# A change to a kernel

A Trainium2 kernel in Tile for eight cores. Each change is traced through the code before it is run; then its result is given, and at the end why.

## The inputs

From the reference program:

~~~python
kernel_name = 'mk_adaln_ffn_d2_seqx_r8_b6a31a'
~~~

The reference program's inputs, by name, type and shape, before any split over the cores:

~~~text
x: bfloat16 [8, 128, 128]
cond_1024: bfloat16 [8, 128]
L0_cond_Wx: bfloat16 [128, 128]
L0_cond_Wh: bfloat16 [128, 128]
L0_cond_b: bfloat16 [128]
L0_ffn_Wg: bfloat16 [16, 128]
L0_ffn_W1: bfloat16 [16, 128, 128]
L0_ffn_b1: bfloat16 [16, 128]
L0_ffn_W2: bfloat16 [16, 128, 128]
L0_ffn_b2: bfloat16 [16, 128]
L0_ffn_W3: bfloat16 [16, 128, 128]
L0_ffn_b3: bfloat16 [16, 128]
L1_cond_weight: bfloat16 [128, 128]
L1_ffn_W1: bfloat16 [512, 128]
L1_ffn_b1: bfloat16 [512]
L1_ffn_W2: bfloat16 [128, 512]
L1_ffn_b2: bfloat16 [128]
~~~

## The kernel

This version passes the check below.

~~~python
import concourse.bass as bass
import concourse.tile as tile
from concourse import mybir
from concourse.masks import make_identity
BF = mybir.dt.bfloat16
F16 = mybir.dt.float16
F32 = mybir.dt.float32
I16 = mybir.dt.int16
I32 = mybir.dt.int32
ACTF = mybir.ActivationFunctionType
ALU = mybir.AluOpType
AX = mybir.AxisListType
ET = mybir.EngineType
T = 128
D = 128
E = 16
H = 512
NCH = 4
CW = T // NCH
NA = 5
NP = 15
NI = 12
KL = NP + NI
KM = 21
TOL_LAST = 2.0 ** -12
TOL_MOE = 2.0 ** -9
def input_shard_spec():
    allc = ("core_a", "core_b", "hbm")
    return {"x": (allc, None, None), "cond_1024": (allc, None)}
def kernel(tc, ins, outs):
    nc = tc.nc
    sb = tc.tile_pool(name="sb", bufs=1)
    ps = tc.tile_pool(name="ps", bufs=1, space=bass.MemoryType.PSUM)
    with sb as sb, ps as ps:
        with tc.manual_schedule(engines={ET.PE, ET.Activation, ET.DVE, ET.SP, ET.Pool}):
            Kernel(tc, nc, ins, outs[0], sb, ps).run()
class Kernel:
    def __init__(self, tc, nc, ins, out, sb, ps):
        self.tc, self.nc, self.ins, self.out, self.sb, self.ps = tc, nc, ins, out, sb, ps
        self.bg = []
        self.npe = 0
        self.fbank = None
        self.credit = dict(PE=0.0, ACT=0.0, DVE=0.0)
    def bank(self, i, shape, dt, name):
        return self.ps.tile(shape, dt, tag=f"b{i}", name=name)
    def t(self, shape, dt, name):
        return self.sb.tile(shape, dt, name=name, tag=name.rstrip("_"))
    def add(self, eng, cost, fn):
        self.bg.append((eng, cost, fn))
    def gap(self, n):
        self.bg.extend([("GAP", 0, None)] * n)
    def slot(self, pe=0.0, act=0.0, dve=0.0):
        c = self.credit
        for e, v in (("PE", pe), ("ACT", act), ("DVE", dve)):
            c[e] = min(c[e] + v, 250.0 if e != "PE" else 110.0)
        while self.bg:
            eng, cost, fn = self.bg[0]
            if eng == "GAP":
                self.bg.pop(0)
                return
            if eng != "POOL":
                if c[eng] <= 0:
                    return
                c[eng] -= cost
            self.bg.pop(0)
            self.npe += eng == "PE"
            fn()
    def fill(self, q, n=128):
        if self.fbank is not None:
            self.nc.tensor.matmul(self.fbank[:, 0:n], lhsT=self.ident[:], rhs=self.onesb[:, 0:n], start=True, stop=True)
            return
        self.nc.tensor.matmul(self.B[q][:, 0:4, :], lhsT=self.onesb[:], rhs=self.zer[:].rearrange("p (a b) -> p a b", b=CW), start=False, stop=True, skip_group_check=True)
    def flush(self):
        while self.bg:
            eng, cost, fn = self.bg.pop(0)
            if fn is not None:
                fn()
    def run(self):
        nc = self.nc
        self.loads()
        self.recur()
        self.check()
        self.moe(True)
        self.tail(True)
        with self.tc.If(self.okv < 2 * D):
            self.redo()
        self.gather()
    def loads(self):
        nc, ins, t = self.nc, self.ins, self.t
        sync, act, gp = nc.sync, nc.scalar, nc.gpsimd
        self.xn = t([T, D], BF, "xn")
        sync.dma_start(out=self.xn[:], in_=ins["x"][0])
        self.brow = t([1, D], BF, "brow")
        act.dma_start(out=self.brow[:], in_=ins["L0_cond_b"].rearrange("(o d) -> o d", o=1))
        self.wx = t([D, D], BF, "wx")
        sync.dma_start(out=self.wx[:], in_=ins["L0_cond_Wx"][:, :])
        self.wh = t([D, D], BF, "wh")
        act.dma_start(out=self.wh[:], in_=ins["L0_cond_Wh"][:, :])
        act.preload_act_table_set("silu_and_others")
        self.ident = t([128, 128], BF, "ident")
        make_identity(nc, self.ident[:])
        self.condc = t([D, 1], BF, "condc")
        gp.dma_start(out=self.condc[:], in_=ins["cond_1024"].rearrange("o d -> d o"))
        self.zer = t([128, 128], BF, "zer")
        nc.vector.memset(self.zer[:], 0.0)
        self.ones1 = t([1, 128], BF, "ones1")
        nc.vector.memset(self.ones1[:], 1.0)
        self.hb = [t([D, T + 1], F16, f"hb{i}") for i in range(2)]
        self.dl = [t([D, T + 1], F16, f"dl{i}") for i in range(4)]
        for a in self.hb + self.dl:
            nc.vector.memset(a[:, 0:1], 0.0)
        self.onesb = t([128, 128], BF, "onesb")
        nc.vector.memset(self.onesb[:], 1.0)
        self.g12 = t([T, 12], F32, "g12")
        gp.memset(self.g12[:], 1e30)
        self.m20 = t([T, 20], F32, "m20")
        gp.memset(self.m20[:], 1e30)
        self.gg = t([T, H + 2], F32, "gg")
        gp.memset(self.gg[:, H:H + 2], 1e-5)
        self.v1T = t([128, H], BF, "v1T")
        sync.dma_start_transpose(out=self.v1T[:], in_=ins["L1_ffn_W1"][:, :])
        self.cw = t([D, D], BF, "cw")
        gp.dma_start(out=self.cw[:], in_=ins["L1_cond_weight"][:, :])
        self.v2n = t([D, H], BF, "v2n")
        gp.dma_start(out=self.v2n[:], in_=ins["L1_ffn_W2"][:, :])
        self.b1n = t([128, 128], BF, "b1n")
        gp.memset(self.b1n[:], 0.0)
        gp.dma_start(out=self.b1n[0:E, :], in_=ins["L0_ffn_b1"][:, :])
        self.b3n = t([128, 128], BF, "b3n")
        gp.memset(self.b3n[:], 0.0)
        gp.dma_start(out=self.b3n[0:E, :], in_=ins["L0_ffn_b3"][:, :])
        self.b2n = t([E, 128], BF, "b2n")
        gp.dma_start(out=self.b2n[:], in_=ins["L0_ffn_b2"][:, :])
        self.c1b = t([128, H], BF, "c1b")
        gp.dma_start(out=self.c1b[:], in_=ins["L1_ffn_b1"].rearrange("(o h) -> o h", o=1).broadcast_to([128, H]))
        self.c2b = t([128, D], BF, "c2b")
        gp.dma_start(out=self.c2b[:], in_=ins["L1_ffn_b2"].rearrange("(o h) -> o h", o=1).broadcast_to([128, D]))
        self.w1T = t([128, E, 128], BF, "w1T")
        self.w3T = t([128, E, 128], BF, "w3T")
        self.w2T = t([128, E, 128], BF, "w2T")
        self.wgT = t([D, E], BF, "wgT")
        for dst, nm in ((self.w1T, "L0_ffn_W1"), (self.w3T, "L0_ffn_W3"), (self.w2T, "L0_ffn_W2")):
            sync.dma_start_transpose(out=dst[:].rearrange("p e b -> p (e b)"), in_=ins[nm].rearrange("e a b -> (e a) b"))
        sync.dma_start_transpose(out=self.wgT[:], in_=ins["L0_ffn_Wg"][:, :])
    def recur(self):
        nc, t, bank = self.nc, self.t, self.bank
        wx, wh = self.wx, self.wh
        self.xT = xT = t([D, T], BF, "xT")
        whn = t([D, D], BF, "whn")
        NB = NP - NA + 2
        NS = NA - 1
        B = self.B = [bank(4 + q, [D, 16, CW], F32, f"jb{q}") for q in range(NCH)]
        for q in range(NCH):
            nc.tensor.matmul(B[q][:], lhsT=self.zer[:], rhs=self.zer[:, 0:CW].unsqueeze(1).broadcast_to([128, 16, CW]), start=True, stop=True)
        xTp = bank(0, [D, T], BF, "xTp")
        nc.tensor.transpose(out=xTp[:], in_=self.xn[:], identity=self.ident[:])
        nc.vector.tensor_copy(out=xT[:], in_=xTp[:])
        xw = B[3][:, 12:16, :].rearrange("p a b -> p (a b)")
        A = [bank(q, [D, NS, CW], F32, f"ja{q}") for q in range(NCH)]
        nc.tensor.matmul(xw, lhsT=self.brow[:], rhs=self.ones1[:], start=False, stop=True, skip_group_check=True)
        for q in (1, 2, 3, 0):
            nc.tensor.matmul(A[q][:], lhsT=self.brow[:], rhs=self.ones1[:, 0:NS * CW], start=True, stop=False)
        nc.tensor.matmul(xw, lhsT=wx[:], rhs=xT[:], start=False, stop=True, skip_group_check=True)
        for q in range(NCH):
            rhs = xT[:, q * CW:(q + 1) * CW].unsqueeze(1).broadcast_to([D, NS, CW])
            nc.tensor.matmul(A[q][:], lhsT=wx[:], rhs=rhs, start=False, stop=True)
        nc.tensor.matmul(A[0][:, :, 0], lhsT=wh[:], rhs=self.condc[:].broadcast_to([D, NS]), start=False, stop=True, skip_group_check=True)
        for q in range(NCH):
            nc.scalar.activation(out=self.hb[1][:, q * CW + 1:(q + 1) * CW + 1], in_=xw[:, q * CW:(q + 1) * CW], func=ACTF.Tanh)
        for q in range(NCH):
            nc.vector.tensor_copy(out=B[q][:, 0:NB, :], in_=xw[:, q * CW:(q + 1) * CW].unsqueeze(1).broadcast_to([D, NB, CW]))
        nc.vector.tensor_scalar(out=whn[:], in0=wh[:], scalar1=-1.0, scalar2=None, op0=ALU.mult)
        self.prep()
        hb, dl = self.hb, self.dl
        for k in range(2, NP + 1):
            if k == NA + 1:
                self.fbank = bank(3, [128, 128], F32, "fbank")
            src, dst = hb[(k - 1) % 2], hb[k % 2]
            for q in range(NCH):
                pt, s = (A[q], k - 2) if k <= NA else (B[q], k - 1 - NA)
                if k == NA + 1 and q == 0:
                    nc.tensor.matmul(B[0][:, 0:NB, 0], lhsT=wh[:], rhs=self.condc[:].broadcast_to([D, NB]), start=False, stop=True, skip_group_check=True)
                if k > 1:
                    nc.tensor.matmul(pt[:, s, :], lhsT=wh[:], rhs=src[:, q * CW:(q + 1) * CW], start=False, stop=True, skip_group_check=True)
                nc.scalar.activation(out=dst[:, q * CW + 1:(q + 1) * CW + 1], in_=pt[:, s, :], func=ACTF.Tanh)
                if k > NA:
                    n = self.npe
                    self.slot(pe=90, act=35, dve=119)
                    if self.npe == n:
                        self.fill(q, 96)
        H0 = hb[NP % 2]
        self.H0 = H0
        self.hm = t([D, T], F16, "hm")
        t32 = [[t([D, CW], F32, f"t32_{i}{q}") for q in range(NCH)] for i in range(2)]
        self.experts(True)
        for k in range(NP + 1, KL + 1):
            j = k - NP - 1
            for q in range(NCH):
                z = B[q][:, NB - 2 + j % 2, :]
                if j < 2:
                    nc.tensor.matmul(z, lhsT=wh[:], rhs=H0[:, q * CW:(q + 1) * CW], start=False, stop=True, skip_group_check=True)
                elif j > 2:
                    nc.tensor.matmul(z, lhsT=whn[:], rhs=dl[(k - 3) % 4][:, q * CW:(q + 1) * CW], start=False, stop=True, skip_group_check=True)
                if j > 0:
                    nc.tensor.matmul(z, lhsT=wh[:], rhs=dl[(k - 1) % 4][:, q * CW:(q + 1) * CW], start=False, stop=True, skip_group_check=True)
                tt = t32[k % 2][q]
                nc.scalar.activation(out=tt[:], in_=z, func=ACTF.Tanh)
                nc.vector.tensor_tensor(out=dl[k % 4][:, q * CW + 1:(q + 1) * CW + 1], in0=tt[:], in1=H0[:, q * CW + 1:(q + 1) * CW + 1], op=ALU.subtract)
                if k == KM and q == NCH - 1:
                    nc.gpsimd.tensor_tensor(out=self.hm[:], in0=H0[:, 1:T + 1], in1=dl[k % 4][:, 1:T + 1], op=ALU.add)
                    self.gap(7)
                    self.experts(False)
                if j >= 1:
                    n = self.npe
                    self.slot(pe=120, act=85, dve=70)
                    if self.npe == n:
                        self.fill((q + 1) % NCH)
        self.dK, self.dP = dl[KL % 4], dl[(KL - 1) % 4]
    def check(self):
        gp, t = self.nc.gpsimd, self.t
        H0, dK = self.H0[:, 1:T + 1], self.dK[:, 1:T + 1]
        c1 = t([D, T], F32, "c1")
        c2 = t([D, T], F32, "c2")
        self.ok = t([D, 2, T], BF, "ok")
        gp.tensor_tensor(out=c1[:], in0=dK, in1=self.dP[:, 1:T + 1], op=ALU.subtract)
        gp.tensor_tensor(out=c2[:], in0=self.hm[:], in1=H0, op=ALU.subtract)
        gp.tensor_tensor(out=c2[:], in0=c2[:], in1=dK, op=ALU.subtract)
        for i, (c, tol) in enumerate(((c1, TOL_LAST), (c2, TOL_MOE))):
            gp.tensor_tensor(out=c[:], in0=c[:], in1=c[:], op=ALU.mult)
            gp.tensor_scalar(out=self.ok[:, i, :], in0=c[:], scalar1=tol * tol, scalar2=None, op0=ALU.is_le)
    def redo(self):
        nc, t, bank = self.nc, self.t, self.bank
        H0, dK = self.H0, self.dK
        f32 = t([D, T], F32, "f32")
        def base():
            z = bank(0, [D, T], F32, "zf")
            nc.tensor.matmul(z[:], lhsT=self.brow[:], rhs=self.ones1[:], start=True, stop=False)
            nc.tensor.matmul(z[:], lhsT=self.wx[:], rhs=self.xT[:], start=False, stop=False)
            nc.tensor.matmul(z[:], lhsT=self.wh[:], rhs=H0[:, 0:T], start=False, stop=True)
            nc.tensor.matmul(z[:, 0:1], lhsT=self.wh[:], rhs=self.condc[:], start=False, stop=True, skip_group_check=True)
            return z
        with self.tc.For_i(0, T):
            z = base()
            nc.scalar.activation(out=H0[:, 1:T + 1], in_=z[:], func=ACTF.Tanh)
        nc.vector.memset(dK[:], 0.0)
        with self.tc.For_i(0, T):
            z = base()
            nc.tensor.matmul(z[:], lhsT=self.wh[:], rhs=dK[:, 0:T], start=False, stop=True, skip_group_check=True)
            nc.scalar.activation(out=f32[:], in_=z[:], func=ACTF.Tanh)
            nc.vector.tensor_tensor(out=dK[:, 1:T + 1], in0=f32[:], in1=H0[:, 1:T + 1], op=ALU.subtract)
        nc.vector.tensor_tensor(out=self.hm[:], in0=H0[:, 1:T + 1], in1=dK[:, 1:T + 1], op=ALU.add)
        self.moe(False)
        self.tail(False)
    def prep(self):
        nc, t, bank = self.nc, self.t, self.bank
        scale = 1.0 / (128.0 ** 0.5)
        ys = t([D, 1], F32, "ys")
        pr = t([D, D], F32, "pr")
        prs = t([D, D], BF, "prs")
        self.cwm = t([D, D], BF, "cwm")
        nc.gpsimd.tensor_scalar(out=ys[:], in0=self.condc[:], scalar1=scale, scalar2=None, op0=ALU.mult)
        nc.gpsimd.tensor_scalar(out=pr[:], in0=self.cw[:], scalar1=ys[:], scalar2=None, op0=ALU.mult)
        nc.gpsimd.tensor_tensor(out=prs[:], in0=pr[:], in1=pr[:], op=ALU.mult)
        dps = [None, None]
        dc = t([D, 1], F32, "dc")
        dp = t([D, 1], F32, "dp")
        mh = t([D, 1], F32, "mh")
        nc.gpsimd.memset(mh[:], -0.5)
        dh = t([D, 1], BF, "dh")
        dhf = t([D, 1], F32, "dhf")
        dlo = t([D, 1], F32, "dlo")
        dgh = t([D, D], BF, "dgh")
        dgl = t([D, D], BF, "dgl")
        def dmm():
            dps[0] = bank(0, [D, 1], F32, "dps")
            nc.tensor.matmul(dps[0][:], lhsT=prs[:], rhs=self.onesb[:, 0:1], start=True, stop=True)
        def dbc():
            dps[1] = bank(0, [D, D], F32, "dpb")
            nc.tensor.matmul(dps[1][:], lhsT=self.onesb[:], rhs=dgh[:], start=True, stop=False)
        def dbc2():
            nc.tensor.matmul(dps[1][:], lhsT=self.onesb[:], rhs=dgl[:], start=False, stop=True)
        def dpow():
            nc.vector.tensor_scalar(out=dc[:], in0=dps[0][:], scalar1=1e-8, scalar2=None, op0=ALU.add)
            nc.gpsimd.tensor_tensor(out=dp[:], in0=dc[:], in1=mh[:], op=ALU.pow)
            nc.gpsimd.tensor_copy(out=dh[:], in_=dp[:])
            nc.gpsimd.tensor_copy(out=dhf[:], in_=dh[:])
            nc.gpsimd.tensor_tensor(out=dlo[:], in0=dp[:], in1=dhf[:], op=ALU.subtract)
            nc.gpsimd.tensor_scalar(out=dgh[:], in0=self.ident[:], scalar1=dhf[:], scalar2=None, op0=ALU.mult)
            nc.gpsimd.tensor_scalar(out=dgl[:], in0=self.ident[:], scalar1=dlo[:], scalar2=None, op0=ALU.mult)
        v = nc.vector
        srcs = (self.v1T[:], self.v2n[:])
        asum = t([128, 2], F32, "asum")
        hl = t([128, 4], BF, "hl")
        tmp = t([128, 2], F32, "tmp")
        self.ws = t([128, 2], F32, "ws")
        rw = t([128, 2], F32, "rw")
        wi = t([128, 2, H], I16, "wi")
        mp = [None]
        for i in range(2):
            self.add("DVE", 600, lambda i=i: v.tensor_reduce(out=asum[:, i:i + 1], in_=srcs[i], axis=AX.X, op=ALU.add, apply_absolute_value=True))
        self.add("DVE", 70, lambda: v.tensor_copy(out=hl[:, 0:2], in_=asum[:]))
        self.add("DVE", 70, lambda: v.tensor_tensor(out=hl[:, 2:4], in0=asum[:], in1=hl[:, 0:2], op=ALU.subtract))
        self.gap(7)
        def mm():
            mp[0] = bank(1, [128, 4], F32, "mp")
            nc.tensor.matmul(mp[0][:], lhsT=self.onesb[:], rhs=hl[:], start=True, stop=True)
        self.add("PE", 30, mm)
        self.add("PE", 30, dmm)
        self.gap(2)
        self.add("DVE", 70, lambda: v.tensor_reduce(out=tmp[:], in_=mp[0][:].rearrange("p (a b) -> p b a", b=2), axis=AX.X, op=ALU.add))
        self.add("DVE", 70, lambda: v.tensor_scalar(out=self.ws[:], in0=tmp[:], scalar1=1.0 / 65536.0, scalar2=1e-5, op0=ALU.mult, op1=ALU.max))
        self.add("DVE", 70, lambda: v.reciprocal(out=rw[:], in_=self.ws[:]))
        self.add("DVE", 70, dpow)
        for i in (1, 0):
            self.add("DVE", 200, lambda i=i: v.tensor_scalar(out=wi[:, i, 0:256], in0=srcs[i][:, 0:256], scalar1=rw[:, i:i + 1], scalar2=None, op0=ALU.mult))
            self.add("DVE", 200, lambda i=i: v.tensor_scalar(out=wi[:, i, 256:512], in0=srcs[i][:, 256:512], scalar1=rw[:, i:i + 1], scalar2=None, op0=ALU.mult))
            for h in range(2):
                self.add("DVE", 135, lambda i=i, h=h: v.tensor_scalar(out=srcs[i][:, h * 256:h * 256 + 256], in0=wi[:, i, h * 256:h * 256 + 256], scalar1=1.0, scalar2=-1.0, op0=ALU.min, op1=ALU.max))
        self.v2T = t([128, 4, D], BF, "v2T")
        vp = [None]
        for r in range(4):
            def tr(r=r):
                if r == 0:
                    vp[0] = bank(1, [128, 4, D], BF, "v2p")
                nc.tensor.transpose(out=vp[0][:, r, :], in_=self.v2n[:, r * 128:(r + 1) * 128], identity=self.ident[:])
            self.add("PE", 107, tr)
        for r in range(2):
            self.add("DVE", 200, lambda r=r: v.tensor_copy(out=self.v2T[:, 2 * r:2 * r + 2, :], in_=vp[0][:, 2 * r:2 * r + 2, :]))
        self.gap(10)
        self.add("PE", 107, dbc)
        self.add("PE", 107, dbc2)
        self.gap(3)
        self.add("DVE", 260, lambda: v.scalar_tensor_tensor(out=self.cwm[:], in0=dps[1][:], scalar=ys[:], in1=self.cw[:], op0=ALU.mult, op1=ALU.mult))
    def up(self, g, bk):
        nc = self.nc
        u = [None, None]
        self.u[g] = u
        pres, mms = [], []
        for i, (bn, w) in enumerate(((self.b1n, self.w1T), (self.b3n, self.w3T))):
            for j in range(4):
                def pre(i=i, j=j, bn=bn):
                    if j == 0:
                        if bk[i] == 3:
                            self.fbank = None
                        u[i] = self.bank(bk[i], [128, 4, T], F32, f"u{i}_{g}")
                    nc.tensor.matmul(u[i][:, j, :], lhsT=bn[:], rhs=self.ident[:, 4 * g + j:4 * g + j + 1].broadcast_to([128, T]), start=(j == 0), stop=True, skip_group_check=True)
                pres.append(pre)
                def mm(i=i, j=j, w=w):
                    nc.tensor.matmul(u[i][:, j, :], lhsT=w[:, 4 * g + j, :], rhs=self.hm[:], start=False, stop=True, skip_group_check=True)
                mms.append(mm)
        return pres, mms
    def experts(self, first):
        if first:
            self.u = [None] * 4
            self.mm01 = []
            for g in range(2):
                pres, mms = self.up(g, (2 * g, 2 * g + 1))
                self.mm01 += mms
                for f in pres:
                    self.add("PE", 75, f)
        else:
            for f in self.mm01:
                self.add("PE", 75, f)
    def moe(self, first):
        nc, t, bank = self.nc, self.t, self.bank
        v, a = nc.vector, nc.scalar
        g12, m20 = self.g12, self.m20
        if first:
            self.flush()
        else:
            for g in range(2):
                for fs in self.up(g, (2 * g, 2 * g + 1)):
                    for f in fs:
                        f()
        scp = bank(6, [T, E], F32, "scp")
        nc.tensor.matmul(scp[:], lhsT=self.H0[:, 1:T + 1], rhs=self.wgT[:], start=True, stop=False)
        nc.tensor.matmul(scp[:], lhsT=self.dK[:, 1:T + 1], rhs=self.wgT[:], start=False, stop=True)
        a1 = [t([128, 4, T], BF, f"a1_{g}") for g in range(4)]
        a2 = [t([128, 4, T], BF, f"a2_{g}") for g in range(4)]
        y = [None] * 4
        ident = self.ident
        def silu(g):
            a.activation(out=a1[g][:], in_=self.u[g][0][:], func=ACTF.Silu)
        def mul(g, j, n=1):
            v.tensor_tensor(out=a2[g][:, j:j + n, :], in0=self.u[g][1][:, j:j + n, :], in1=a1[g][:, j:j + n, :], op=ALU.mult)
        def down(g, bk):
            y[g] = bank(bk, [T, 4, D], F32, f"y_{g}")
            for j in range(4):
                nc.tensor.matmul(y[g][:, j, :], lhsT=a2[g][:, j, :], rhs=self.w2T[:, 4 * g + j, :], start=(j == 0), stop=True, skip_group_check=True)
        silu(0)
        p2, m2 = self.up(2, (4, 5))
        p3, m3 = self.up(3, (7, 6))
        for f in p2[:4] + m2[:4] + p2[4:] + m2[4:] + p3[:4] + m3[:4]:
            f()
        v.tensor_reduce(out=g12[:, 0:4], in_=scp[:].rearrange("p (g k) -> p g k", k=4), axis=AX.X, op=ALU.max)
        xg = t([T, E], F32, "xg")
        v.tensor_scalar(out=xg[:], in0=scp[:], scalar1=1e-20, scalar2=None, op0=ALU.add)
        sg = t([T, E], F32, "sg")
        a.activation(out=sg[:], in_=xg[:], func=ACTF.Silu)
        silu(1)
        g8 = t([T, 8], F32, "g8")
        v.max(out=g8[:], in_=g12[:, 0:10])
        rx = t([T, E], F32, "rx")
        v.reciprocal(out=rx[:], in_=xg[:])
        gr = t([T, 10], F32, "gr")
        v.match_replace(out=gr[:], in_to_replace=g8[:], in_values=g12[:, 0:10], imm_value=2e30)
        mul(0, 0)
        v.scalar_tensor_tensor(out=m20[:, 0:16].rearrange("p (g k) -> p g k", k=4), in0=gr[:, 0:4].unsqueeze(2).broadcast_to([T, 4, 4]), scalar=1e30,
                               in1=scp[:].rearrange("p (g k) -> p g k", k=4), op0=ALU.subtract, op1=ALU.min)
        for f in p3[4:] + m3[4:]:
            f()
        s = t([T, E], F32, "s")
        v.tensor_tensor(out=s[:], in0=sg[:], in1=rx[:], op=ALU.mult)
        mul(0, 1)
        m8 = t([T, 8], F32, "m8")
        v.max(out=m8[:], in_=m20[:])
        mul(0, 2, 2)
        down(0, 0)
        silu(2)
        silu(3)
        mr = t([T, 20], F32, "mr")
        v.match_replace(out=mr[:], in_to_replace=m8[:], in_values=m20[:], imm_value=2e30)
        mul(1, 0)
        wsel = t([T, E], F32, "wsel")
        wsum = t([T, 1], F32, "wsum")
        v.scalar_tensor_tensor(out=wsel[:], in0=mr[:, 0:16], scalar=1.5e30, in1=s[:], op0=ALU.is_ge, op1=ALU.mult, accum_out=wsum[:])
        mul(1, 1)
        wrs = t([T, 1], F32, "wrs")
        v.reciprocal(out=wrs[:], in_=wsum[:])
        mul(1, 2)
        wgt = t([T, E], F32, "wgt")
        v.tensor_scalar(out=wgt[:], in0=wsel[:], scalar1=wrs[:], scalar2=2.5, op0=ALU.mult, op1=ALU.mult)
        wgb = t([T, E], BF, "wgb")
        v.tensor_copy(out=wgb[:], in_=wgt[:])
        ysb = t([T, E, D], BF, "ysb")
        def ev_act(e):
            a.activation(out=ysb[:, e, :], in_=y[e // 4][:, e % 4, :], func=ACTF.Copy, scale=wgt[:, e:e + 1])
        def ev_dve(e, n):
            g, j = e // 4, e % 4
            v.tensor_tensor(out=ysb[:, e:e + n, :], in0=y[g][:, j:j + n, :], in1=wgt[:, e:e + n].unsqueeze(2).broadcast_to([T, n, D]), op=ALU.mult)
        def acc(es, last=False):
            for e in es:
                nc.tensor.matmul(x1a[:], lhsT=ysb[:, e, :], rhs=ident[:], start=False, stop=last and e == es[-1])
        wTp = bank(1, [E, T], BF, "wTp")
        nc.tensor.transpose(out=wTp[:], in_=wgb[:], identity=ident[:])
        wT = t([E, T], BF, "wT")
        for e in range(3):
            ev_act(e)
        a.copy(out=wT[:], in_=wTp[:])
        ev_act(3)
        mul(1, 3)
        down(1, 2)
        x1a = bank(3, [D, T], F32, "x1a")
        nc.tensor.matmul(x1a[:], lhsT=self.xn[:], rhs=ident[:], start=True, stop=False)
        mul(2, 0, 4)
        down(2, 4)
        mul(3, 0, 4)
        down(3, 7)
        nc.tensor.matmul(x1a[:], lhsT=self.b2n[:], rhs=wT[:], start=False, stop=False)
        acc((0, 1, 2, 3))
        ev_dve(4, 4)
        for e in (12, 13, 14, 15):
            ev_act(e)
        acc((4, 5, 6, 7))
        ev_dve(8, 4)
        acc((12, 13, 8, 9, 10, 11, 14, 15), last=True)
        a.preload_act_table_set("gelu_and_others")
        z = self.z = bank(0, [T, D + 1], F32, "z")
        v.memset(z[:, D:D + 1], 1e-5)
        self.x1T = t([D, T], BF, "x1T")
        v.tensor_copy(out=self.x1T[:], in_=x1a[:])
    def tail(self, first):
        nc, t, bank = self.nc, self.t, self.bank
        v = nc.vector
        x1T, ident, gg, z = self.x1T, self.ident, self.gg, self.z
        fb = bank(2, [128, 128], F32, "fb")
        def fill(n):
            for _ in range(n):
                nc.tensor.matmul(fb[:], lhsT=ident[:], rhs=self.onesb[:], start=True, stop=True)
        nc.tensor.matmul(z[:, 0:D], lhsT=x1T[:], rhs=self.cwm[:], start=True, stop=True)
        if first:
            cnt = bank(4, [1, T], F32, "cnt")
            for i in range(2):
                nc.tensor.matmul(cnt[:], lhsT=self.onesb[:, 0:1], rhs=self.ok[:, i, :], start=(i == 0), stop=(i == 1))
            self.flag = t([1, 1], I32, "flag")
        x1p = bank(1, [T, D], F32, "x1q")
        nc.tensor.matmul(x1p[:], lhsT=x1T[:], rhs=ident[:], start=True, stop=True)
        fill(10)
        am1 = t([T, 1], F32, "am1")
        v.tensor_reduce(out=am1[:], in_=z[:], axis=AX.X, op=ALU.max, apply_absolute_value=True)
        r1 = t([T, 1], F32, "r1")
        v.reciprocal(out=r1[:], in_=am1[:])
        if first:
            v.tensor_reduce(out=self.flag[:], in_=cnt[:], axis=AX.X, op=ALU.min)
        al = t([T, 1], F32, "al")
        v.scalar_tensor_tensor(out=al[:], in0=am1[:], scalar=1.0 / 127.0, in1=self.ws[:, 0:1], op0=ALU.mult, op1=ALU.mult)
        zi = t([T, D], I16, "zi")
        v.tensor_scalar(out=zi[:], in0=z[:, 0:D], scalar1=r1[:], scalar2=127.0, op0=ALU.mult, op1=ALU.mult)
        xb = t([T, D], F32, "xb")
        v.tensor_tensor(out=xb[:], in0=x1p[:], in1=self.c2b[:], op=ALU.add)
        zT_ps = bank(5, [D, T], BF, "zT_ps")
        nc.tensor.transpose(out=zT_ps[:], in_=zi[:].bitcast(BF), identity=ident[:])
        fill(4)
        zqT = t([D, T], BF, "zqT")
        v.tensor_scalar(out=zqT[:], in0=zT_ps[:].bitcast(I16), scalar1=-128.0, scalar2=127.0, op0=ALU.max, op1=ALU.min)
        hh = t([T, H], F32, "hh")
        hps = []
        cut = 200
        cuts = ((0, cut), (cut, H))
        for i, (c0, c1) in enumerate(cuts):
            hp = bank(3 + i, [T, c1 - c0], F32, f"hp{i}")
            nc.tensor.matmul(hp[:], lhsT=zqT[:], rhs=self.v1T[:, c0:c1], start=True, stop=True)
            hps.append(hp)
        fill(22)
        for i, (c0, c1) in enumerate(cuts):
            v.scalar_tensor_tensor(out=hh[:, c0:c1], in0=hps[i][:], scalar=al[:], in1=self.c1b[:, c0:c1], op0=ALU.mult, op1=ALU.add)
            nc.scalar.activation(out=gg[:, c0:c1], in_=hh[:, c0:c1], func=ACTF.Gelu)
        v.tensor_reduce(out=gg[:, H:H + 1], in_=gg[:, 0:cut], axis=AX.X, op=ALU.max, apply_absolute_value=True)
        am2 = t([T, 1], F32, "am2")
        v.tensor_reduce(out=am2[:], in_=gg[:, cut:H + 2], axis=AX.X, op=ALU.max, apply_absolute_value=True)
        r2 = t([T, 1], F32, "r2")
        v.reciprocal(out=r2[:], in_=am2[:])
        be = t([T, 1], F32, "be")
        v.scalar_tensor_tensor(out=be[:], in0=am2[:], scalar=1.0 / 127.0, in1=self.ws[:, 1:2], op0=ALU.mult, op1=ALU.mult)
        gi = t([T, 4, 128], I16, "gi")
        gqT = t([128, 4, T], BF, "gqT")
        op_ = bank(5, [T, D], F32, "op")
        gT = [bank(6, [128, 2, T], BF, "gT0"), bank(7, [128, 2, T], BF, "gT1")]
        for i in range(2):
            v.tensor_scalar(out=gi[:, 2 * i:2 * i + 2, :].rearrange("p a b -> p (a b)"), in0=gg[:, 256 * i:256 * i + 256], scalar1=r2[:], scalar2=127.0, op0=ALU.mult, op1=ALU.mult)
            for r in range(2):
                nc.tensor.transpose(out=gT[i][:, r, :], in_=gi[:, 2 * i + r, :].bitcast(BF), identity=ident[:])
        for i in range(2):
            v.tensor_scalar(out=gqT[:, 2 * i:2 * i + 2, :], in0=gT[i][:].bitcast(I16), scalar1=-128.0, scalar2=127.0, op0=ALU.max, op1=ALU.min)
            for r in (2 * i, 2 * i + 1):
                nc.tensor.matmul(op_[:], lhsT=gqT[:, r, :], rhs=self.v2T[:, r, :], start=(r == 0), stop=(r == 3))
        if first:
            self.okv = nc.values_load(self.flag[0:1, 0:1], min_val=0, max_val=2 * D)
            self.mine = t([T, D], BF, "mine")
        v.scalar_tensor_tensor(out=self.mine[:], in0=op_[:], scalar=be[:], in1=xb[:], op0=ALU.mult, op1=ALU.add)
    def gather(self):
        nc, tc, t = self.nc, self.tc, self.t
        every = t([T, 8, D], BF, "every")
        with tc.collective(replica_groups=[list(range(8))], shared_outs=[every[:]], sems=1) as cc:
            (recv,) = cc.sems
            inc = cc.remote_dma_broadcast_einops(every[:], self.mine[:], remote_sem=recv, repeat="R (a b) f -> S (R a) b f", sizes=dict(b=8))
            cc.wait_inc(recv, inc, acquire=[every[:]])
        nc.sync.dma_start(out=self.out.rearrange("r (a b) f -> (r a) b f", b=8), in_=every[:])
~~~

## The check

Each version is built for the chip and then run in the instruction-level simulator with its race detector on. The run must end, and the outputs must be finite and agree with the reference within bounds. A version can fail by a data race, a semaphore race, a deadlock, NaN or inf, wrong values, a read of memory that it has not written, or a refusal by the build. The simulator fills memory that was never written with NaN and refuses most reads of bytes that still belong to an earlier tile. Tile gives a tile its slot at its first write; tiles of one tag take their slots in the order in which the code first writes them, while other ready work may be reordered; a deadlock over slots is found when the kernel is built. The race detector takes semaphore waits and drains, with what follows from them, as order. Queue order serves between TensorE's matmuls and transposes, except in the row-tile case below; on another engine it does not order a compute instruction's write after an earlier compute instruction's read, whatever the distance. It also counts as data races, when nothing orders them, two engines on one PSUM bank and 32-partition quadrant, reads included; two matmuls from different row tiles of one tiling mode into one bank and quadrant; and two Pool instructions in which different Q7 cores both read or both write the same 16 partitions, the cores being counted from each operand's start partition. A wait on an engine's compute instruction covers its earlier compute instructions. Most reads of SBUF or PSUM bytes last written under another tensor's name are refused, padding included.

## Change 1, to the kernel above

~~~diff
--- before.py
+++ after.py
@@ -1,6 +1,8 @@
 import concourse.bass as bass
 import concourse.tile as tile
 from concourse import mybir
+from concourse.kernels.custom_comms.operand import get_peer_info
+from concourse.libnrt import PhysicalAddress, logical_to_physical_core_id
 from concourse.masks import make_identity
 BF = mybir.dt.bfloat16
 F16 = mybir.dt.float16
@@ -539,10 +541,17 @@
             self.mine = t([T, D], BF, "mine")
         v.scalar_tensor_tensor(out=self.mine[:], in0=op_[:], scalar=be[:], in1=xb[:], op0=ALU.mult, op1=ALU.add)
     def gather(self):
-        nc, tc, t = self.nc, self.tc, self.t
-        every = t([T, 8, D], BF, "every")
-        with tc.collective(replica_groups=[list(range(8))], shared_outs=[every[:]], sems=1) as cc:
-            (recv,) = cc.sems
-            inc = cc.remote_dma_broadcast_einops(every[:], self.mine[:], remote_sem=recv, repeat="R (a b) f -> S (R a) b f", sizes=dict(b=8))
-            cc.wait_inc(recv, inc, acquire=[every[:]])
-        nc.sync.dma_start(out=self.out.rearrange("r (a b) f -> (r a) b f", b=8), in_=every[:])
+        nc, tc = self.nc, self.tc
+        dr = tc.tile_pool(name="dr", bufs=1, space=bass.MemoryType.DRAM)
+        with dr as dr:
+            every = dr.tile([8, T, D], BF, name="every")
+            with tc.collective(replica_groups=[list(range(8))], shared_outs=[every[:]], sems=1) as cc:
+                (recv,) = cc.sems
+                for arm in tc.SwitchCoreId(engines=[ET.Pool], n=128):
+                    r = arm.logical % 8
+                    pas = [PhysicalAddress.from_phys(logical_to_physical_core_id(arm.logical - r + i, 0), node_id=0) for i in range(8)]
+                    to = [get_peer_info(pa, pas[0]) for pa in pas]
+                    cc.remote_dma(every[r], self.mine[:], remote_sem=recv, pid=to[r].peer_pid, routing_id=to[r].peer_routing_id, dma_engine_mask=to[r].peer_dma_mask)
+                    if r == 0:
+                        cc.wait_inc(recv, sum(bin(p.peer_dma_mask).count("1") for p in to), acquire=[every[:]])
+            nc.sync.dma_start(out=self.out[:, :, :], in_=every[:])
~~~

### Trace

1. The diff, hunk by hunk.
 - Imports: `get_peer_info`, `PhysicalAddress` and `logical_to_physical_core_id` are added. No buffer is touched.
 - `gather`, buffer: `every` was an SBUF tile `[T, 8, D]` in `sb`. It becomes a DRAM tile `[8, T, D]` in a new pool `dr`, `bufs=1`, 8·128·128·2 = 262144 bytes.
 - `gather`, transfer: one `remote_dma_broadcast_einops` per core becomes one `cc.remote_dma(every[r], self.mine[:], ...)` per arm of a core-id switch on Pool, with `recv` as the remote semaphore.
 - `gather`, wait: `cc.wait_inc(recv, inc, acquire=[every[:]])` on all cores becomes a wait under `if r == 0`.
 - `gather`, store: the rearranged SBUF-to-output DMA becomes `self.out[:, :, :]` from `every[:]`, still on SP and outside the switch.

2. New names and space. `dr` and `every` are defined before use. DRAM is used for 256 KiB only. In SBUF the tag `every` (8·128·2 = 2048 bytes per partition) disappears, so SBUF use falls. No other code names `every`. Space closes.

3. Shapes. `every[r]` is `[128, 128]` BF and `self.mine` is `[T, D]` BF, 128 partitions of 256 bytes. There is no cast. `self.out` was viewed before as `"r (a b) f -> (r a) b f"`, so it has three axes r, t, f, that is `[8, 128, 128]`, equal to `every`. The layout matches without any rearrangement: row r of `every` is core r's `mine`, token order unchanged. The Trainium skill allows DMA from SBUF to HBM and from HBM to HBM, and the store's `[8, 128, 128]` names each destination element once. Operands are legal.

4. Does every arm choose a sensible target? Run the arms.
 - `arm.logical = 0`: r = 0, `pas[i]` is core i, `to[0]` comes from `get_peer_info(pas[0], pas[0])`.
 - `arm.logical = 3`: r = 3, base 3 − 3 = 0, `pas[i]` is again core 0+i, `to[3] = get_peer_info(pas[3], pas[0])`.
 - `arm.logical = 7`: base 0, `to[7] = get_peer_info(pas[7], pas[0])`.
 - `arm.logical = 127`: r = 7, base 120, with the same pattern inside its own group of eight.
 Every entry pairs a core with `pas[0]`, and arm r's send uses only `to[r]`. The body of `get_peer_info` is not printed. The reading that fits the wait is source `pa`, peer `pas[0]`: each core sends once, to the group's core 0.

5. Does the receive count on core 0 match? The wait asks for the sum over eight peers of the set bits of `peer_dma_mask`. Arm r sends with `dma_engine_mask=to[r].peer_dma_mask`, and all eight senders, core 0 included, raise `recv` of core 0. If each engine named in a mask raises it by one, the total is exactly the sum, and no partial set of landings can meet it. The increment per engine is inside the helper, so this rests on the mask rule the author uses. The sum waits for all, so different increments cannot meet the wait early. On this count core 0 is consistent.

6. Is core 0's SP read ordered after the landing? The chain is remote data, `recv`, Pool's `wait_inc` with `acquire=[every[:]]`, then the SP DMA reading `every`. The acquire marks `every` for dependency tracking, so the SP DMA follows Pool's switch. The Trainium skill's DMA page says that the full completion count means the data has landed, and core 0 waits for the full sum. Core 0 closes.

7. Is `mine` complete before it is sent? `self.mine` is written by DVE's `scalar_tensor_tensor` in `tail(True)`, or rewritten in `redo` under `If(self.okv < 2 * D)`. Arm r reads `self.mine[:]` on Pool's queue as a tracked operand, as the broadcast did. Nothing writes `mine` after `gather` starts, so the local removal of a wait on cores 1 to 7 opens no overwrite of the source.

8. Now the removed waits. Before, every core received all eight blocks and waited on its own `recv`. After, who writes `every` on core 1? The candidates are:
 - `cc.remote_dma(every[1], ...)` run by core 1: its pid and routing id come from `to[1]`, so the bytes land in core 0's `every`, not in core 1's.
 - Arms of other cores: all target `pas[0]`.
 - Any memset or local DMA into `every`: none is printed.
 So core 1's DRAM tile `every` gets 0 of its 262144 bytes. The same holds for core 4 and core 7.

9. Who reads it? `nc.sync.dma_start(out=self.out[:, :, :], in_=every[:])` stands after the collective's `with`, outside `for arm in tc.SwitchCoreId(...)` and outside `if r == 0`. All eight cores run it. On cores 1 to 7 it reads 8·128·128 elements that nothing wrote there, with no `wait_inc` before it. The simulator's fill for such memory is NaN.

10. Could the DRAM tile be one memory common to the eight cores, which would close this? The chip page of the Trainium skill gives each HBM stack to two NeuronCores, so eight cores span four stacks. A tile from `tc.tile_pool(..., space=DRAM)` is allocated in each core's program, and the send names a peer pid and routing id precisely because core 0's copy is elsewhere. Even were it common, cores 1 to 7 would read it without waiting, which would be a race instead. Either way the read is not covered.

11. Could the output of cores 1 to 7 be unimportant? `input_shard_spec` shards inputs; no output specification is printed. The kernel above delivered the full `[8, T, D]` to every core. Whether all copies are compared is not on the page. The read itself happens regardless of what is compared.

12. Other places. A deadlock has no printed ground: cores 1 to 7 wait on nothing new, and core 0's wait is met by eight sends. The alternative reading of `get_peer_info`, in which `to[r]` names core r as destination, would leave core 0 with one block of eight and its wait unmet; the doubled `pas[0]` makes this less likely. The Pool-only switch touches no PSUM.

13. Weighing. The certain fault on every schedule is the unconditional store on cores 1 to 7 from a DRAM tile that only core 0's copy receives. It is met as a read of never-written memory, with NaN as its consequence. The forecast is a failure of that kind; a pass remains possible only if the other cores' copies are neither checked nor traced.

Verdict before the run: it reads memory that it has not written, or goes out of bounds (chance of passing: 22 in 100).

### Result

The version produced NaN or inf.

~~~text
concourse.bass_interp.WorkerFailure: Worker process crashed during simulation: 3 (exit code 1), 5 (exit code 1), 6 (exit code 1), 7 (exit code 1), 8 (exit code 1)
Worker 3 raised bass_rust.NonfiniteError: every_1246 has 131072 nan elements, 100%
(The other workers' errors are in this exception's `raised`, and on stderr.)
~~~

## Why change 1 failed

Another version passed the same check. Against the failing version:

~~~diff
--- before.py
+++ after.py
@@ -547,11 +547,11 @@
             every = dr.tile([8, T, D], BF, name="every")
             with tc.collective(replica_groups=[list(range(8))], shared_outs=[every[:]], sems=1) as cc:
                 (recv,) = cc.sems
-                for arm in tc.SwitchCoreId(engines=[ET.Pool], n=128):
+                for arm in tc.SwitchCoreId(engines=[ET.Pool, ET.SP], n=128):
                     r = arm.logical % 8
                     pas = [PhysicalAddress.from_phys(logical_to_physical_core_id(arm.logical - r + i, 0), node_id=0) for i in range(8)]
                     to = [get_peer_info(pa, pas[0]) for pa in pas]
                     cc.remote_dma(every[r], self.mine[:], remote_sem=recv, pid=to[r].peer_pid, routing_id=to[r].peer_routing_id, dma_engine_mask=to[r].peer_dma_mask)
                     if r == 0:
                         cc.wait_inc(recv, sum(bin(p.peer_dma_mask).count("1") for p in to), acquire=[every[:]])
-            nc.sync.dma_start(out=self.out[:, :, :], in_=every[:])
+                        nc.sync.dma_start(out=self.out[:, :, :], in_=every[:])
~~~

Every arm sends with `cc.remote_dma(every[r], self.mine[:], ...)` to `to[r]`, built by `get_peer_info(pas[r], pas[0])`, so all eight blocks go to core 0's `every`. The store `nc.sync.dma_start(out=self.out[:, :, :], in_=every[:])` stands after the switch, so all eight cores run it. The `wait_inc` here only declares a count for the buffer it acquires, `every`. After the join that store waits for the largest announced count, and the join pads the arms that announced less, so cores 1 to 7 go on without any data.

Their `every` is unwritten DRAM. Worker 3 reports 131072 NaN elements, 100%; 8·128·128 = 131072, so not one of its rows had arrived when it was read. The message names only the tensor, but that store is the one printed instruction that reads `every`. The list goes up to 8, so worker 1 is likely core 0; why workers 2 and 4 are not listed is not shown.

The deciding rule comes from the message and the simulator's NaN fill: a plain DMA must not read unwritten float DRAM. The repair adds `ET.SP` to the switch and moves the store under `if r == 0`. Only the core that received the blocks now reads them, so the read is gone and not merely hidden.

On a chip (not run) core 0's result would be complete and the other cores' stores would copy stale bytes into outputs that the passing version leaves unstored, so only the checker objects.

The trace in hindsight. The forecast was right: an unwritten read with NaN as its consequence; the result is recorded as the NaN. Steps 8 and 9 decided it.

Step 6, "Pool's `wait_inc`": it executes nothing; the SP store itself waits. Step 9, "with no `wait_inc` before it", step 10, "without waiting", and step 12, "wait on nothing new": after the join the store waits for the largest count, which padding supplies on cores 1 to 7.

Step 4 guessed at the unprinted `get_peer_info`. The passing version settles it: under step 12's alternative core 0 would have received one block of eight and its wait would not have been met. Worker 3's 100% agrees but would not settle it alone, since its store waited only for padding and not for a landing. Step 5's increment per engine was also a guess; the pass supports it. Step 11's doubt closes: the check accepts a version in which only core 0 stores.

To carry over. When an all-core broadcast becomes a send to one core, check that every later read of the receive buffer sits in that core's arm, because a count padded at the join lets the other cores read a buffer nobody filled.
